# A change to a kernel

A Trainium2 kernel in raw Bass. Each change is traced through the code before it is run; then its result is given, and at the end why.

## The inputs

From the reference program:

~~~python
kernel_name = 'mk_gnn_preln_d2_gnn_r32_5f2463'
~~~

The reference program's inputs, by name, type and shape:

~~~text
x: float32 [3125, 128]
src: int32 [103125]
dst: int32 [103125]
edge_weight: float32 [103125]
L0_gnn_W_S_w: float32 [128, 128]
L0_gnn_W_S_b: float32 [128]
L0_gnn_W_N_w: float32 [128, 128]
L0_gnn_W_N_b: float32 [128]
L1_gnn_Wq: float32 [128, 128]
L1_gnn_bq: float32 [128]
L1_gnn_Wk: float32 [128, 128]
L1_gnn_bk: float32 [128]
L1_gnn_Wv: float32 [128, 128]
L1_gnn_bv: float32 [128]
L1_gnn_Ws: float32 [128, 128]
L1_gnn_bs: float32 [128]
~~~

## The kernel

This version passes the check below. Parts that the changes do not touch are left out, as marked.

~~~python
import math
from contextlib import ExitStack
import numpy as np
import concourse.bass as bass
from concourse import mybir
ALU = mybir.AluOpType
ACT = mybir.ActivationFunctionType
AX = mybir.AxisListType.X
F32 = mybir.dt.float32
BF16 = mybir.dt.bfloat16
I32 = mybir.dt.int32
P = 128
N = 3125
D = 128
E = 103125
NT = -(-N // P)
NP = NT * P
EPS = 1e-5
CHUNK = 256
NCH = -(-E // CHUNK)
EP = NCH * CHUNK
EC = EP // P
PAD_NODE = 1 << 20
TAIL = P
SLOTS = P
WORDS = 5
W_KEY, W_LO, W_W = 0, 1, 2
QN = 32
NQ = NP // (2 * QN)
NB = -(-NQ // 4)
NW = NB
WG = [(0, 2), (2, 3), (5, 3), (8, 3), (11, 2)]
LN_ACT = 17
LN_DVE = NT - LN_ACT
KEYS = 2 * NT
GP = 8
PW = 1024 // GP
TWO = 2
BLOCKS = 4
HOTS = BLOCKS + 1
NG = QN // GP
FIELDS = 5
F_KEY, F_LO, F_W = 0, 1, 2
assert sum(n for _, n in WG) == NW
assert EC * P == EP and NQ % 2 == 0 and 2 * KEYS <= PW
TINY = 2.0 ** -60
EULER = math.e
STEEP = 2.0 ** 60
FLOOR = 2.0 ** 60
PC = [(a, min(4, NT - a)) for a in range(0, NT, 4)]
NPC = len(PC)
TURNS = (((0, 1, 2), (3, 4), (5, 6), ()), ((0, 1), (2, 3), (4,), (5, 6)))
SUMS = ((None, 0, 1, 2), (3, 4, 5, 6))
ADDS = (((4, 5), (6, None)), ((0, 1), (2, 3)))
SLOTS0 = 2 * NG
assert NPC < SLOTS0 and NPC % 2 == 1 and NT % 2 == 1
HC = 5
NC = NT // HC
CW = HC * P
assert NC * HC == NT
SG = [(0, 7), (7, 6), (13, 6), (19, 6)]
NSG = len(SG)
LIFT = 1
LIFTED = SG[LIFT][0] * P
RING = 4
LOOP_FROM, LOOPS = 3, (NT - 4) // RING
LOOP_TO = LOOP_FROM + LOOPS * RING
STEPS = NT + 3
assert sum(n for _, n in SG) == NT and NSG % 2 == 0 and LOOP_TO < NT
TG = [(a, min(4, NT - a)) for a in range(0, NT, 4)]
FD = 640
NF = NP // FD
FH = FD // 2
def build_gnn(nc, x, dst, dst_next, dst_far, dst_rows, samples, src, edge_weight, ids, consts, slow_iota,
              ws_t, wn_t, wq, wk, wv, wskip, b_s, b_n, bq, bk, bv, b_skip, out):
    outer = ExitStack()
    with outer:
        def sem(name):
            return outer.enter_context(nc.semaphore(name))
        def sb(stack, name, shape, dt=F32):
            return stack.enter_context(nc.sbuf_tensor(name, shape, dt))
        records = nc.dram_tensor("records", (EP + TAIL, WORDS), F32).ap()
        gt = nc.dram_tensor("gt", (NT, P, NT, P), F32).ap()
        wt = nc.dram_tensor("wt", (NT, P, NT, P), F32).ap()
        bank = [outer.enter_context(nc.psum_tensor(f"bank{i}", [P, 2, 512], F32)) for i in range(4)]
        def ps(i):
            return bank[i // 2][:, i % 2, :]
        xs = sb(outer, "xs", [P, NT, D])
# ... lines 89 to 104 left out
        WS_, WN_, WQ_, WK_, WV_, WX_ = range(6)
# ... lines 106 to 144 left out
        s_hnev = sem("s_hnev")
        def end_stage(eng, k):
            eng.drain().then_inc(stage_end, 1)
            eng.wait_ge(stage_end, 5 * (k - 1))
        def start_slow(eng):
            eng.drain().then_inc(slow_start, 1)
            eng.wait_ge(slow_start, 5)
# ... lines 152 to 187 left out
        win32 = win[:].rearrange("p k (e f) -> p k e f", f=WORDS)
        s1.close()
        s2 = ExitStack()
        oh_lo = sb(s2, "oh_lo", [P, 2, QN // TWO, P, TWO], BF16)
        oh_key = sb(s2, "oh_key", [P, 2, QN // TWO, BLOCKS * KEYS, TWO], BF16)
        gst0 = sb(s2, "gst0", [P, NT, P])
        wst0 = sb(s2, "wst0", [P, P * NT])
        gst1 = sb(s2, "gst1", [P, NT, P])
        wst1 = sb(s2, "wst1", [P, P * NT])
        gst, wst = (gst0, gst1), (wst0, wst1)
        wsb1 = sb(s2, "wsb1", [P, NP])
        wsb = (qT, wsb1)
        past_gl = sb(s2, "past_gl", [P, P * 4])
        xn = sb(s2, "xn", [P, 2, HC, D])
        hc = sb(s2, "hc", [P, CW])
        stats = sb(s2, "stats", [P, HC, 6])
        mv = sb(s2, "mv", [P, HC, 2])
        ln_c = sb(s2, "ln_c", [P, 2, 2, HC])
        s2.close()
        s2f = ExitStack()
        f_dst = sb(s2f, "f_dst", [P, EC])
        f_src = sb(s2f, "f_src", [P, EC])
        f_w = sb(s2f, "f_w", [P, EC])
        f_i = sb(s2f, "f_i", [P, 2, EC], I32)
        f_dnum = sb(s2f, "f_dnum", [P, FD])
# ... lines 213 to 225 left out
        vals = sb(s34, "vals", [P, NT, D + 1])
        turned, l0_ev, l0_mm, l0_add = (sem(n) for n in ("turned", "l0_ev", "l0_mm", "l0_add"))
        fs_wl = [sem("fs_wl0"), sem("fs_wl1")]
        ln_step, xn_scaled, xn_ready, ln_std, ln_inv, ln_done, xn_turned, hc_ready = (
            sem(n) for n in ("ln_step", "xn_scaled", "xn_ready", "ln_std", "ln_inv", "ln_done", "xn_turned", "hc_ready"))
        k_mm, q_mm, v_mm, skip_mm, proj_a, proj_v, s_qb = (
            sem(n) for n in ("k_mm", "q_mm", "v_mm", "skip_mm", "proj_a", "proj_v", "s_qb"))
        s4 = ExitStack()
        mx = sb(s4, "mx", [P, P])
        mcol = sb(s4, "mcol", [P, 1])
        diag = sb(s4, "diag", [P, P])
        mbc = sb(s4, "mbc", [P, 2, P])
        rden = sb(s4, "rden", [P, 2, 1])
        pre = sb(s4, "pre", [P, 2, D])
        pos = sb(s4, "pos", [P, 2, D])
        neg = sb(s4, "neg", [P, 2, D])
        res = sb(s4, "res", [P, 2, D])
        sm = sb(s4, "sm", [P, RING, NT * P])
        gl_sb = sb(s4, "gl_sb", [P, RING, NT * P])
        s4.close()
        s34.close()
        absent = hv[:].bitcast(BF16).rearrange("p t f -> p (t f)").rearrange("p (k c) -> p k c", k=2)
        gl = [sem(f"gl{k}") for k in range(RING)]
        absent_ready, lifted = sem("absent_ready"), sem("lifted")
        s_ready, masked, mx_ready, mt_ready, m_ready, dg_ready, mb_ready, mbc_ready = (
            sem(n) for n in ("s_ready", "masked", "mx_ready", "mt_ready", "m_ready", "dg_ready", "mb_ready", "mbc_ready"))
        sub_done, exp_done, num_ready, rd_ready, pre_ready = (
            sem(n) for n in ("sub_done", "exp_done", "num_ready", "rd_ready", "pre_ready"))
        pos_ready, pos_step, elu_exp, out_ready = (sem(n) for n in ("pos_ready", "pos_step", "elu_exp", "out_ready"))
        out_st = [sem("out_st0"), sem("out_st1")]
        block = outer.enter_context(nc.Block())
        def score_bank(g):
            return bank[g % 2][:].rearrange("p a b -> p (a b)")
        def live(t):
            return not isinstance(t, int) or 0 <= t < NT
        def window_field(b, f):
            return xin[:, b, :] if f == F_KEY else win4[:, b, :, 2 * (W_LO + f - F_LO) + 1]
        def pair(i):
            return bank[i][:].rearrange("p a b -> p (a b)")
        @block.sync
        def _(sp):
            sp.dma_start(ctab[:], consts).then_inc(s_const, 16)
            sp.dma_start(nid[:], ids).then_inc(s_const, 16)
            sp.dma_start(src_i[:], src.rearrange("(p c) -> p c", p=P)).then_inc(s_src, 16)
            sp.dma_start(w_in[:], edge_weight.rearrange("(p c) -> p c", p=P)).then_inc(s_w, 16)
            sp.dma_start(dst_i[:], dst.rearrange("(p c) -> p c", p=P)).then_inc(s_dst, 16)
# ... lines 272 to 281 left out
            for i, b in enumerate((b_n, bv, b_skip, b_s)):
                sp.dma_start(brow[:, i, :], b.rearrange("(a f) -> a f", a=1).to_broadcast([P, D])).then_inc(s_wts, 16)
            for s, n in ((groups, 2 * NG), (evacs, 4), (st[0], 16), (st[1], 16), (turned, NPC + 1), (l0_ev, 2),
                         (l0_mm, 2 * NPC), (l0_add, NPC + 2), (masked, 2), (num_ready, RING), (mbc_ready, 1), (sub_done, 2 * NSG),
# ... lines 286 to 295 left out
            def load_w(t, v):
                tile = sp.snap(t) if not isinstance(t, int) else t
                sp.wait_ge(turned, NPC * t + 1)
                sp.dma_start(wst[v][:],
                             wt[bass.ds(tile, 1), :, :, :].rearrange("b p h n -> (b p) (h n)")).then_inc(fs_wl[v], 16)
            with sp.If(fast):
                def store_tile(i, v):
                    tile = sp.snap(i * 2 + v)
                    sp.wait_ge(evacs, 4 + (i * 2 + v + 1) * (4 * NG))
                    sp.dma_start(gt[bass.ds(tile, 1), :, :, :].rearrange("b p h n -> (b p) (h n)"),
                                 gst[v][:].rearrange("p h n -> p (h n)")).then_inc(st[v], 16)
# ... lines 307 to 325 left out
                                f_g[:, k, :].rearrange("p (b n) -> p b n", n=P)).then_inc(fs_st, 16)
                        sp.wait_ge(fs_st, (c * NT + h) * 32 + 32)
                        sp.sem_inc(fs_free, 1)
                with sp.Fori(0, NT // 2) as i:
                    load_w(i * 2, 0)
                    load_w(i * 2 + 1, 1)
                load_w(NT - 1, 0)
            end_stage(sp, 2)
            def load_g(t, v):
                tile = t if isinstance(t, int) else sp.snap(t)
                if not isinstance(t, int) or t >= RING:
                    sp.wait_ge(masked, 2 + (t - RING + 1) * NSG)
                sp.dma_start(gl_sb[:, v, :], gt[bass.ds(tile, 1), :, :, :].rearrange("b p h n -> (b p) (h n)")).then_inc(gl[v], 16)
            for t in range(RING):
                load_g(t, t)
            end_stage(sp, 3)
            def store_rows(t, u):
                sp.wait_ge(out_ready, 2 + t + 1)
                if isinstance(t, int):
                    rows = min(P, N - t * P)
                    sp.dma_start(out[t * P:t * P + rows, :], res[0:rows, u, :]).then_inc(out_st[u], 16)
                else:
                    sp.dma_start(out[bass.ds(sp.snap(t * P), P), :], res[:, u, :]).then_inc(out_st[u], 16)
            load_g(RING, 0)
            with sp.Fori(0, (NT - 5) // RING) as i:
# ... lines 351 to 358 left out
        def _(pool):
            pool.dma_start(samp_f[:], samples.to_broadcast([P, NCH])).then_inc(s_samp, 16)
            pool.memset(xs[:, NT - 1, :], 0.0).then_inc(s_x0, 1)
            pool.memset(ones[:], 1.0).then_inc(s_init, 1)
# ... lines 363 to 366 left out
            for g, (a, n) in enumerate(WG):
                pool.wait_ge(s_idx, g + 1)
                for k in range(a, a + n):
                    pool.indirect_dma_start(chunk[:, k, :], None, dst_rows,
                                            bass.IndirectOffsetOnAxis(first_i[:, k:k + 1], 0)).then_inc(s_chunk[g], 16)
            pool.wait_ge(s_flag, 1)
            fast = pool.value_load(flag[0:1, 0:1], min_val=0, max_val=1)
            def neighbour_features():
                pool.wait_ge(s_wts, 16 * 12)
                for n, (a, k) in enumerate(TG):
                    pool.wait_ge(s_hnev, n + 1)
                    pool.tensor_tensor(hv[:, a:a + k, :], hv[:, a:a + k, :], brow[:, 0:1, :].to_broadcast([P, k, D]),
                                       ALU.add).then_inc(s_hvb, 1)
            with pool.If(fast):
                pool.wait_ge(s_recst, 32)
                for g, (a, n) in enumerate(WG):
                    pool.wait_ge(s_start, g + 1)
                    for k in range(a, a + n):
                        pool.indirect_dma_start(win[:, k, :], None, records,
                                                bass.IndirectOffsetOnAxis(start_i[:, k:k + 1], 0)).then_inc(s_win[g], 16)
                neighbour_features()
            with pool.Else():
                neighbour_features()
                start_slow(pool)
            end_stage(pool, 2)
            pool.memset(vals[:, :, D:D + 1], 1.0)
            for d in range(NC):
                pool.wait_ge(ln_done, d + 1)
                if d >= 2:
                    pool.wait_ge(xn_turned, d - 1)
                inv, shift = (ln_c[:, d % 2, r, :].unsqueeze(2).to_broadcast([P, HC, D]) for r in range(2))
                pool.tensor_tensor(xn[:, d % 2, :, :], xs[:, d * HC:(d + 1) * HC, :], inv, ALU.mult).then_inc(xn_scaled, 1)
                pool.wait_ge(xn_scaled, d + 1)
                pool.tensor_tensor(xn[:, d % 2, :, :], xn[:, d % 2, :, :], shift, ALU.add).then_inc(xn_ready, 1)
            end_stage(pool, 3)
            def subtract_max(t, v):
                pool.wait_ge(mbc_ready, 1 + t + 1)
                for a, n in SG:
                    part = sm[:, v, a * P:(a + n) * P].rearrange("p (h d) -> p h d", d=P)
                    pool.tensor_tensor(part, part, mbc[:, v % 2:v % 2 + 1, :].to_broadcast([P, n, P]),
                                       ALU.subtract).then_inc(sub_done, 1)
            def elu_rows(t, u, uses):
                pool.wait_ge(pos_ready, t + 1)
                pool.wait_ge(out_st[u], 16 * uses + 16)
                pool.tensor_tensor(res[:, u, :], pos[:, u, :],
                                   xs[:, bass.ds(t, 1), :].rearrange("p t f -> p (t f)"), ALU.add).then_inc(pos_step, 1)
                pool.wait_ge(pos_step, t + 1)
                pool.wait_ge(elu_exp, 3 * t + 3)
                pool.tensor_tensor(res[:, u, :], res[:, u, :], neg[:, u, :], ALU.add).then_inc(out_ready, 1)
            def pool_step(t, v, uses):
                if live(t - 1):
                    subtract_max(t - 1, (v - 1) % RING)
                if live(t - 3):
                    elu_rows(t - 3, (v - 3) % 2, uses)
# ... lines 421 to 428 left out
        def _(act):
            act.wait_ge(s_w, 16)
            nc.scalar.activation(w_in[:], w_in[:], ACT.Exp, scale=-1.0).then_inc(s_ewx, 1)
            act.wait_ge(s_split, 1)
            nc.scalar.copy(rec[:, :, W_LO], src_lo[:]).then_inc(s_rec, 1)
# ... lines 434 to 436 left out
            act.wait_ge(s_const, 32)
            nc.scalar.copy(lo_tab[:], ctab[:, 0:P].unsqueeze(2).to_broadcast([P, P, TWO])).then_inc(s_tab, 1)
            nc.scalar.copy(key_tab[:], ctab[:, 2 * P:2 * P + KEYS].unsqueeze(2).to_broadcast([P, KEYS, TWO])).then_inc(s_tab, 1)
            act.wait_ge(s_init, 5)
            act.wait_ge(s_x, 32)
# ... lines 442 to 451 left out
            act.wait_ge(s_lnd, 2)
            nc.scalar.activation(rstd[:], rstd[:], ACT.Sqrt, bias=eps_col[:, 0:1], scale=1.0 / D).then_inc(s_std, 1)
            act.wait_ge(s_flag, 1)
            fast = act.value_load(flag[0:1, 0:1], min_val=0, max_val=1)
            def normalise(n):
                a, k = TG[n]
                for t in range(a, a + k):
                    ins = nc.scalar.activation(kt3[:, t, :], xs[:, t, :], ACT.Relu, bias=nmean[:, t:t + 1],
                                               scale=mean[:, t:t + 1])
                ins.then_inc(s_xn, 1)
            def copy_turned(n):
                a, k = TG[n]
                act.wait_ge(s_tp, n + 1)
                nc.scalar.copy(hT[:, a * P:(a + k) * P], ps(n % 2)[:, 0:k * P]).then_inc(s_hT, 1)
            def act_features(from_, to):
                for n in range(from_, to):
                    if n < len(TG):
                        normalise(n)
                    if n >= 1:
                        copy_turned(n - 1)
            def act_neighbours(from_, to):
                for n in range(from_, to):
                    a, k = TG[n]
                    act.wait_ge(s_hn, n + 1)
                    nc.scalar.copy(hv[:, a:a + k, :].rearrange("p t f -> p (t f)"), ps(6 + n % 2)[:, 0:k * D]).then_inc(s_hnev, 1)
            def take_windows(from_, to):
                for b in range(WG[from_][0], sum(WG[to - 1])):
                    act.wait_ge(s_xt, b + 1)
                    nc.scalar.copy(xt[:, :, b * P:(b + 1) * P],
                                   ps(4 + b % 2).bitcast(BF16)[:, 0:FIELDS * P].rearrange("p (f n) -> p f n", f=FIELDS)
                                   ).then_inc(s_xtev, 1)
            def act_piece(s, w, j, q):
                a, n = PC[j][0], PC[j][1] * P
                at = (w + j) % 2
                act.wait_ge(turned, NPC + 1 + NPC * s + j + 1)
                act.wait_ge(l0_mm, NPC * (q + 1) + j + 1)
                nc.scalar.copy(wsb[w][:, a * P:a * P + n], ps(4 + at)[:, 0:n]).then_inc(l0_ev, 1)
            act.wait_ge(s_ln, 3)
            act.wait_ge(s_wts, 16 * 12)
            with act.If(fast):
                def evacuate(t, v, uses, j):
                    u, g = j // NG, j % NG
                    if j == 0:
                        act.wait_ge(st[v], uses * 16 + 16)
                        act.wait_ge(turned, NPC * t + 1)
                    act.wait_ge(groups, 2 * NG + t * SLOTS0 + j + 1)
                    cells = pair(g % 2).rearrange("p (j c) -> p j c", c=PW)
                    node = u * 2 * QN + g * 2 * GP
                    counts = cells[:, :, 0:KEYS].rearrange("p j (s h) -> p h j s", s=2)
                    place = gst[v][:, :, node:node + 2 * GP].rearrange("p h (j s) -> p h j s", s=2)
                    nc.scalar.activation(place, counts, ACT.Ln, bias=tiny_col[:, 0:1], scale=EULER).then_inc(evacs, 1)
                    sums = wst[v][:, node * NT:(node + 2 * GP) * NT].rearrange("p (j c) -> p j c", c=KEYS)
                    nc.scalar.copy(sums, cells[:, :, KEYS:2 * KEYS]).then_inc(evacs, 1)
                def act_tile(t, v, uses, p):
                    for j in range(SLOTS0):
                        evacuate(t, v, uses, j)
                        if isinstance(t, int) and t == 0 and j == 3:
                            act_neighbours(4, len(TG))
                            take_windows(1, 3)
                        if isinstance(t, int) and t == 0 and j == 7:
                            take_windows(3, 5)
                        if p is not None and j % 2 == 1:
                            for piece in TURNS[v][j // 2]:
                                act_piece(t - 1, 1 - v, piece, p)
# ... lines 516 to 527 left out
            with act.Else():
# ... lines 529 to 531 left out
                act.wait_ge(fs_load, 64)
                nc.scalar.activation(f_w[:], f_w[:], ACT.Exp, scale=-1.0).then_inc(fs_exp, 1)
                with act.Fori(0, NF) as c:
                    with act.Fori(0, NT) as h:
                        act.wait_ge(fs_mm, c * NT + h + 1)
                        act.wait_ge(fs_free, c * NT + h + 1)
                        for a in range(2):
                            nc.scalar.activation(f_g[:, 0, a * FH:(a + 1) * FH], ps(a)[:, 0:FH], ACT.Ln,
                                                 bias=tiny_col[:, 0:1], scale=EULER).then_inc(fs_ev, 1)
                            nc.scalar.copy(f_g[:, 1, a * FH:(a + 1) * FH], ps(2 + a)[:, 0:FH]).then_inc(fs_ev, 1)
                def act_turn(s, w):
                    for j in range(NPC):
                        act_piece(s, w, j, s - 1)
                with act.Fori(0, NT // 2) as i:
                    act_turn(i * 2, 0)
                    act_turn(i * 2 + 1, 1)
                act_turn(NT - 1, 0)
            end_stage(act, 2)
            def root(d):
                act.wait_ge(ln_step, d * 3 + 3)
                nc.scalar.activation(ln_c[:, d % 2, 0, :], mv[:, :, 1], ACT.Sqrt, bias=eps_col[:, 0:1]).then_inc(ln_std, 1)
            def mark_absent(t, v, turn):
                act.wait_ge(gl[v], turn * 16 + 16)
                if not isinstance(t, int) or t >= 2:
                    act.wait_ge(s_ready, (t - 1) * NSG)
                nc.scalar.activation(absent[:, v % 2, LIFTED:], gl_sb[:, v, LIFTED:], ACT.Relu, scale=-STEEP).then_inc(absent_ready, 1)
            root(0)
            root(1)
            act.wait_ge(s_qb, 1)
            for d in range(NC):
                cols = slice(d * CW, (d + 1) * CW)
                act.wait_ge(xn_turned, d + 1)
                nc.scalar.activation(hc[:], pair(1)[:, 0:CW], ACT.Relu).then_inc(hc_ready, 1)
                act.wait_ge(k_mm, d + 1)
                nc.scalar.activation(kT[:, cols], pair(2)[:, 0:CW], ACT.Identity, bias=bcol[:, 1:2]).then_inc(proj_a, 1)
                act.wait_ge(q_mm, d + 1)
                nc.scalar.activation(qT[:, cols], pair(0)[:, 0:CW], ACT.Identity, bias=bcol[:, 2:3],
                                     scale=float(D) ** -0.5).then_inc(proj_a, 1)
                if d + 2 < NC:
                    root(d + 2)
                if d in (1, 3):
                    mark_absent(d // 2, d // 2, 0)
            end_stage(act, 3)
            def act_step(t, v, turn):
                if not live(t - 1) and live(t + 2):
                    mark_absent(t + 2, (v + 2) % RING, turn + (v + 2) // RING)
                if live(t - 1):
                    w, s = (v - 1) % RING, t - 1
                    act.wait_ge(mb_ready, s + 1)
                    act.wait_ge(sub_done, s * NSG + NSG)
                    nc.scalar.copy(mbc[:, w % 2, :], ps(7)[:, 0:P]).then_inc(mbc_ready, 1)
                    for g, (a, n) in enumerate(SG):
                        act.wait_ge(sub_done, 2 * NSG + s * NSG + g + 1)
                        part = sm[:, w, a * P:(a + n) * P]
                        nc.scalar.activation(part, part, ACT.Exp).then_inc(exp_done, 1)
                        if g == NSG - 2 and live(t + 2):
                            mark_absent(t + 2, (v + 2) % RING, turn + (v + 2) // RING)
                if live(t - 3):
                    d, part = t - 3, neg[:, (v - 3) % 2, :]
                    act.wait_ge(pre_ready, 2 + d + 1)
                    act.wait_ge(out_ready, d + 1)
                    nc.scalar.activation(part, pre[:, (v - 3) % 2, :], ACT.Relu, scale=-1.0).then_inc(elu_exp, 1)
                    nc.scalar.activation(pos[:, (v - 3) % 2, :], pre[:, (v - 3) % 2, :], ACT.Relu).then_inc(pos_ready, 1)
                    act.wait_ge(elu_exp, 3 * d + 1)
                    nc.scalar.activation(part, part, ACT.Exp, scale=-1.0).then_inc(elu_exp, 1)
                    act.wait_ge(elu_exp, 3 * d + 2)
                    nc.scalar.activation(part, part, ACT.Identity, bias=-1.0).then_inc(elu_exp, 1)
            for t in range(LOOP_FROM):
                act_step(t, t % RING, t // RING)
# ... lines 601 to 606 left out
        def _(dve):
            steps = [0]
            def step(ins):
                ins.then_inc(v_step, 1)
                steps[0] += 1
                dve.wait_ge(v_step, steps[0])
            V = nc.vector
            dve.wait_ge(s_samp, 16)
            dve.wait_ge(s_const, 32)
            def look_up(g):
                a, n = WG[g]
                for k in range(a, a + n):
                    last = V.tensor_scalar(junk[:, k - a, 0:NCH], samp_f[:], nid[:, 0, k:k + 1], 0.0, ALU.is_lt, ALU.add,
                                           accum_out=cnt[:, k:k + 1])
                    steps[0] += 1
                    last.then_inc(v_step, 1)
                dve.wait_ge(v_step, steps[0])
                step(V.tensor_scalar(first[:, a:a + n], cnt[:, a:a + n], -1.0, 0.0, ALU.add, ALU.max))
                V.tensor_copy(first_i[:, a:a + n], first[:, a:a + n]).then_inc(s_idx, 1)
            def count_chunks(g):
                a, n = WG[g]
                dve.wait_ge(s_chunk[g], 16 * n)
                for k in range(a, a + n):
                    last = V.tensor_scalar(junk[:, k - a, 0:CHUNK], chunk[:, k, :], nid[:, 0, k:k + 1], 0.0, ALU.is_lt,
                                           ALU.add, accum_out=cnt2[:, k:k + 1])
                    steps[0] += 1
                    last.then_inc(v_step, 1)
                dve.wait_ge(v_step, steps[0])
                step(V.scalar_tensor_tensor(out=start_f[:, a:a + n], in0=first[:, a:a + n], scalar=float(CHUNK),
                                            in1=cnt2[:, a:a + n], op0=ALU.mult, op1=ALU.add))
                V.tensor_copy(start_i[:, a:a + n], start_f[:, a:a + n]).then_inc(s_start, 1)
# ... lines 638 to 653 left out
            V.scalar_tensor_tensor(out=rec[:, :, W_KEY], in0=dst_i[:], scalar=float(NT), in1=src_hi[:], op0=ALU.mult,
                                   op1=ALU.add).then_inc(s_recw, 1)
            look_up(3)
            step(V.tensor_scalar(odd_i[:], dst_i[:], 1, None, ALU.bitwise_or))
# ... lines 658 to 667 left out
            dve.wait_ge(s_badsum, 1)
            V.tensor_scalar(flag[:], ps(6)[0:1, 0:1], 0.5, None, ALU.is_lt).then_inc(s_flag, 1)
            dve.wait_ge(s_x, 32)
            for t in range(LN_DVE):
# ... lines 672 to 687 left out
            def open_windows(g):
                a, n = WG[g]
                dve.wait_ge(s_win[g], 16 * n)
                blocks = slice(a, a + n)
                V.tensor_tensor(xin[:, blocks, :], win32[:, blocks, :, W_KEY],
                                nid[:, 1, blocks].unsqueeze(2).to_broadcast([P, n, SLOTS]), ALU.subtract).then_inc(s_xin, 1)
            dve.wait_ge(s_flag, 1)
            fast = dve.value_load(flag[0:1, 0:1], min_val=0, max_val=1)
            def add_sum(q, j, first=False):
                a, n = PC[j]
                dve.wait_ge(l0_mm, 2 * NPC + NPC * q + j + 1)
                part, rows = ps(6 + j % 2)[:, 0:n * P], kt3[:, a:a + n, :]
                if first:
                    V.tensor_tensor(rows, part.rearrange("p (t f) -> p t f", f=D),
                                    brow[:, 3:4, :].to_broadcast([P, n, D]), ALU.add).then_inc(l0_add, 1)
                else:
                    dve.wait_ge(l0_add, 3 + NPC * q + j)
                    flat = kT[:, a * P:(a + n) * P]
                    V.tensor_tensor(flat, flat, part, ALU.add).then_inc(l0_add, 1)
            def tiles(d):
                return slice(d * HC, (d + 1) * HC)
            def rows_in(i):
                return pair(i)[:, 0:CW].rearrange("p (t f) -> p t f", f=D)
            def statistics(d):
                flat = xs[:, tiles(d), :].rearrange("p t f -> p (t f)")
                V.scalar_tensor_tensor(out=flat, in0=kT[:, d * CW:(d + 1) * CW], scalar=0.0, in1=flat, op0=ALU.max,
                                       op1=ALU.add).then_inc(ln_step, 1)
                dve.wait_ge(ln_step, d * 3 + 1)
                for j in range(HC):
                    ins = V.bn_stats(stats[:, j, :], xs[:, d * HC + j, :])
                ins.then_inc(ln_step, 1)
                dve.wait_ge(ln_step, d * 3 + 2)
                for j in range(HC):
                    ins = V.bn_aggr(mv[:, j, :], stats[:, j, :])
                ins.then_inc(ln_step, 1)
            def inverse(d):
                inv, shift = (ln_c[:, d % 2, r, :] for r in range(2))
                if d >= 2:
                    dve.wait_ge(xn_ready, d - 1)
                dve.wait_ge(ln_std, d + 1)
                V.reciprocal(inv, inv).then_inc(ln_inv, 1)
                dve.wait_ge(ln_inv, d + 1)
                V.scalar_tensor_tensor(out=shift, in0=mv[:, :, 0], scalar=-1.0, in1=inv, op0=ALU.mult,
                                       op1=ALU.mult).then_inc(ln_done, 1)
            def dve_last_tile(q):
                for j in range(NPC):
                    add_sum(q, j)
                    if j == 3:
                        dve.wait_ge(l0_add, NPC + 2 + NPC * q + 2)
                        statistics(0)
            with dve.If(fast):
                def quad(t, v, u, p, first=False):
                    q = t * 2 + u
                    dve.wait_ge(groups, (q + 1) * NG)
                    def along(f, n):
                        row = xt[:, f, bass.ds(q * QN, QN)].rearrange("p (m i) -> p m i", i=TWO)
                        return row.unsqueeze(2).to_broadcast([P, QN // TWO, n, TWO])
                    def table(tab, n):
                        return tab[:].unsqueeze(1).to_broadcast([P, QN // TWO, n, TWO])
                    def block(b):
                        return oh_key[:, u, :, b * KEYS:(b + 1) * KEYS, :]
                    V.tensor_tensor(block(0), along(F_KEY, KEYS), table(key_tab, KEYS), ALU.is_equal).then_inc(onehot, 1)
                    early, late = ADDS[v][u] if p is not None else (None, None)
                    if early is not None:
                        add_sum(p, early, first)
                    V.tensor_tensor(oh_lo[:, u, :, :, :], along(F_LO, P), table(lo_tab, P), ALU.is_equal).then_inc(onehot, 1)
                    if late is not None:
                        add_sum(p, late, first)
                    dve.wait_ge(onehot, (t * 2 + u) * HOTS + 1)
                    for w in range(3):
                        V.tensor_tensor(block(1 + w), block(0), along(F_W + w, KEYS), ALU.mult).then_inc(onehot, 1)
                def dve_tile(t, v, p, first=False):
                    quad(t, v, 0, p, first)
                    quad(t, v, 1, p, first)
# ... lines 762 to 783 left out
            with dve.Else():
# ... lines 785 to 791 left out
                def next_numbers(t, by):
                    V.tensor_scalar(t[:], t[:], float(by), None, ALU.add).then_inc(fs_num, 1)
                    dve.wait_ge(fs_num, 1)
                    dve.sem_clear(fs_num)
                with dve.Fori(0, NF):
                    with dve.Fori(0, NT):
                        with dve.Fori(0, EC) as t:
                            dve.wait_ge(fs_used, 1)
                            dve.sem_clear(fs_used)
                            V.tensor_scalar(f_oh[:], f_snum[:], f_src[:, bass.ds(t, 1)], None, ALU.is_equal).then_inc(fs_oh, 1)
                            V.tensor_scalar(f_od[:, 0, :], f_dnum[:], f_dst[:, bass.ds(t, 1)], None,
                                            ALU.is_equal).then_inc(fs_oh, 1)
                            V.tensor_scalar(f_od[:, 1, :], f_dnum[:], f_dst[:, bass.ds(t, 1)], f_w[:, bass.ds(t, 1)],
                                            ALU.is_equal, ALU.mult).then_inc(fs_oh, 1)
                        next_numbers(f_snum, P)
                    next_numbers(f_snum, -NP)
                    next_numbers(f_dnum, FD)
                for j in range(NPC):
                    add_sum(0, j, first=True)
                with dve.Fori(1, NT - 1) as s:
                    for j in range(NPC):
                        add_sum(s, j)
                dve_last_tile(NT - 1)
            end_stage(dve, 2)
            V.tensor_scalar(bcol[:, 2:3], bcol[:, 0:1], float(D) ** -0.5, None, ALU.mult).then_inc(s_qb, 1)
            inverse(0)
            statistics(1)
            for d in range(NC):
                if d + 1 < NC:
                    inverse(d + 1)
                if d + 2 < NC:
                    statistics(d + 2)
                dve.wait_ge(v_mm, d + 1)
                V.tensor_tensor(vals[:, tiles(d), 0:D], rows_in(3), brow[:, 1:2, :].to_broadcast([P, HC, D]),
                                ALU.add).then_inc(proj_v, 1)
                dve.wait_ge(skip_mm, d + 1)
                V.tensor_tensor(hT3[:, tiles(d), :], rows_in(3), brow[:, 2:3, :].to_broadcast([P, HC, D]),
                                ALU.add).then_inc(proj_v, 1)
            end_stage(dve, 3)
            def mask(t, v, g):
                a, n = SG[g]
                dve.wait_ge(s_ready, t * NSG + g + 1)
                if g < LIFT:
                    dve.wait_ge(lifted, t * LIFT + g + 1)
                V.tensor_tensor(sm[:, v, a * P:(a + n) * P], score_bank(g)[:, 0:n * P],
                                gl_sb[:, v, a * P:(a + n) * P], ALU.add).then_inc(masked, 1)
            def lift(t, v, turn, g):
                part = gl_sb[:, v, SG[g][0] * P:(SG[g][0] + SG[g][1]) * P]
                if g == 0:
                    dve.wait_ge(gl[v], turn * 16 + 16)
                V.scalar_tensor_tensor(out=part, in0=part, scalar=STEEP, in1=part, op0=ALU.mult, op1=ALU.min).then_inc(lifted, 1)
            def dve_step(t, v, turn):
                now, before, three = live(t), live(t - 1), live(t - 3)
                u3 = (v - 3) % 2
                if now:
                    dve.wait_ge(gl[v], turn * 16 + 16)
                    dve.wait_ge(num_ready, t + 1)
                    mask(t, v, 0)
                if live(t + 1):
                    lift(t + 1, (v + 1) % RING, turn + (v + 1) // RING, 0)
                if before:
                    dve.wait_ge(mt_ready, t)
                    V.tensor_reduce(mcol[:], ps(6)[:, 0:P], AX, ALU.max).then_inc(m_ready, 1)
                if before:
                    dve.wait_ge(m_ready, t)
                    V.tensor_scalar(diag[:], ident[:], mcol[:, 0:1], -0.5 * FLOOR, ALU.mult, ALU.max).then_inc(dg_ready, 1)
                if three:
                    dve.wait_ge(num_ready, RING + t - 2)
                    V.tensor_scalar(rden[:, u3, :], ps(4 + u3)[:, D:D + 1], 0.5, None, ALU.max).then_inc(rd_ready, 1)
                if now:
                    mask(t, v, 1)
                if three:
                    dve.wait_ge(rd_ready, 2 * (t - 3) + 1)
                    V.reciprocal(rden[:, u3, :], rden[:, u3, :]).then_inc(rd_ready, 1)
                if now:
                    mask(t, v, 2)
                if three:
                    dve.wait_ge(rd_ready, 2 * (t - 3) + 2)
                    dve.wait_ge(out_ready, t - 3 + 1)
                    V.scalar_tensor_tensor(out=pre[:, u3, :], in0=ps(4 + u3)[:, 0:D], scalar=rden[:, u3, :],
                                           in1=hT[:, bass.ds((t - 3) * P, P)], op0=ALU.mult,
                                           op1=ALU.add).then_inc(pre_ready, 1)
                if now:
                    mask(t, v, 3)
                if now:
                    dve.wait_ge(masked, 2 + (t + 1) * NSG)
                    V.tensor_reduce(mx[:], sm[:, v, :].rearrange("p (h d) -> p d h", d=P), AX, ALU.max).then_inc(mx_ready, 1)
            for g in range(LIFT):
                lift(0, 0, 0, g)
            for t in range(LOOP_FROM):
                dve_step(t, t % RING, 0)
            with dve.Fori(0, LOOPS) as i:
                for k in range(RING):
                    dve_step(i * RING + LOOP_FROM + k, (LOOP_FROM + k) % RING, i + (LOOP_FROM + k) // RING)
            for t in range(LOOP_TO, STEPS):
                dve_step(t, t % RING, t // RING)
        @block.tensor
        def _(pe):
            T = nc.tensor
# ... lines 891 to 898 left out
            def turn_features(from_, to):
                for n in range(from_, to):
                    a, k = TG[n]
                    pe.wait_ge(s_xn, n + 1)
                    if n >= 2:
                        pe.wait_ge(s_hT, n - 1)
                    for j in range(k):
                        ins = T.transpose(ps(n % 2)[:, j * P:(j + 1) * P], kt3[:, a + j, :], ident[:])
                    ins.then_inc(s_tp, 1)
            def turn_windows(from_, to):
                for g in range(from_, to):
                    a, n = WG[g]
                    pe.wait_ge(s_xin, g + 1)
                    for b in range(a, a + n):
                        if b >= 2:
                            pe.wait_ge(s_xtev, b - 1)
                        for f in range(FIELDS):
                            ins = T.transpose(ps(4 + b % 2).bitcast(BF16)[:, f * P:(f + 1) * P], window_field(b, f), ident_b[:])
                        ins.then_inc(s_xt, 1)
            def pe_neighbours(from_, to):
                pe.wait_ge(s_wts, 16 * 12)
                for n in range(from_, to):
                    a, k = TG[n]
                    pe.wait_ge(s_hT, n + 1)
                    if n >= 2:
                        pe.wait_ge(s_hnev, n - 1)
                    for j in range(k):
                        ins = T.matmul(ps(6 + n % 2)[:, j * D:(j + 1) * D], hT[:, (a + j) * P:(a + j + 1) * P], wts[:, WN_, :],
                                       start=True, stop=True)
                    ins.then_inc(s_hn, 1)
            def pe_turn(s, w, j, by_node):
                a, n = PC[j]
                at = (w + j) % 2
                pe.wait_ge(l0_ev, NPC * s + j + 1)
                for h in range(n):
                    if by_node:
                        tile = wst[w][:].rearrange("p (n h) -> p n h", h=NT)[:, :, a + h]
                    else:
                        tile = wst[w][:, (a + h) * P:(a + h + 1) * P]
                    ins = T.transpose(ps(4 + at)[:, h * P:(h + 1) * P], tile, ident[:])
                ins.then_inc(turned, 1)
            def pe_sum(q, j, parts, first=False):
                a, k = PC[j]
                if first and j == 0:
                    pe.wait_ge(s_hnev, len(TG))
                    pe.wait_ge(s_hvb, len(TG))
                pe.wait_ge(l0_add, NPC + 2 + NPC * q + max(j - 1, 0))
                for s, w in parts:
                    pe.wait_ge(l0_ev, 2 + NPC * s + j + 1)
                for h in range(k):
                    cols = slice((a + h) * P, (a + h + 1) * P)
# ... lines 950 to 971 left out
                def pe_pair(p, j, first=False):
                    pe_sum(p, j, [(p * 2, 0), (p * 2 + 1, 1)], first)
                def pe_turns(s, w, pieces):
                    for j in pieces:
                        if j == 0:
                            pe.wait_ge(evacs, 4 + (s + 1) * 2 * SLOTS0)
                        pe_turn(s, w, j, True)
# ... lines 979 to 1015 left out
                def edge_column(first, tiles_before=None):
                    pe.wait_ge(fs_oh, 3)
                    pe.sem_clear(fs_oh)
                    if first:
                        pe.wait_ge(fs_ev, tiles_before * 4 + 4)
                    for k in range(2):
                        for a in range(2):
                            ins = T.matmul(ps(2 * k + a)[:, 0:FH], f_oh[:], f_od[:, k, a * FH:(a + 1) * FH], start=first,
                                           stop=False, skip_group_check=True)
                    ins.then_inc(fs_used, 1)
# ... lines 1026 to 1031 left out
                def pe_tile_slow(s, w, uses, first=False):
                    pe.wait_ge(fs_wl[w], uses * 16 + 16)
                    for j in range(NPC + 1):
                        if j < NPC:
                            pe_turn(s, w, j, False)
                        if j >= 1:
                            pe_sum(s, j - 1, [(s, w)], first)
# ... lines 1039 to 1045 left out
            def across(i, w, done):
                for a, n in ((0, 4 * P), (4 * P, CW - 4 * P)):
                    ins = T.matmul(pair(i)[:, a:a + n], wts[:, w, :], hc[:, a:a + n], start=True, stop=True)
                ins.then_inc(done, 1)
            def down(i, w, done):
                for j in range(HC):
                    ins = T.matmul(pair(i)[:, j * D:(j + 1) * D], hc[:, j * P:(j + 1) * P], wts[:, w, :], start=True, stop=True)
                ins.then_inc(done, 1)
# ... lines 1054 to 1061 left out
                    pe.wait_ge(proj_v, d * 2)
                across(2, WK_, k_mm)
                down(3, WV_, v_mm)
                across(0, WQ_, q_mm)
                pe.wait_ge(proj_v, d * 2 + 1)
                down(3, WX_, skip_mm)
            end_stage(pe, 3)
            def scores(t, v, g):
                a, n = SG[g]
                if g == LIFT:
                    pe.wait_ge(absent_ready, t + 1)
                pe.wait_ge(masked, t * NSG + g + 1)
                for b, e in ((0, 4), (4, n)):
                    if g >= LIFT:
                        T.matmul(score_bank(g)[:, b * P:e * P], minus_b[:], absent[:, v % 2, (a + b) * P:(a + e) * P],
                                 start=True, stop=False, skip_group_check=True)
                    for j in range(b, e):
                        ins = T.matmul(score_bank(g)[:, j * P:(j + 1) * P], kT[:, (a + j) * P:(a + j + 1) * P],
                                       qT[:, bass.ds(t * P, P)], start=g < LIFT, stop=True, skip_group_check=True)
                ins.then_inc(s_ready, 1)
            def values(t, v, g):
                a, n = SG[g]
                pe.wait_ge(exp_done, t * NSG + g + 1)
                if g == 0:
                    pe.wait_ge(pre_ready, t + 1)
                for h in range(a, a + n):
                    ins = T.matmul(ps(4 + v % 2)[:, 0:D + 1], sm[:, v, h * P:(h + 1) * P], vals[:, h, :], start=h == 0,
                                   stop=h == NT - 1)
                if g == NSG - 1:
                    ins.then_inc(num_ready, 1)
            def pe_step(t, v):
                now, before, two = live(t), live(t - 1), live(t - 2)
                following = live(t + 1)
                if before:
                    pe.wait_ge(mx_ready, t)
                    T.transpose(ps(6)[:, 0:P], mx[:], ident[:]).then_inc(mt_ready, 1)
                if now:
                    scores(t, v, 2)
                    scores(t, v, 3)
                if before:
                    pe.wait_ge(dg_ready, t)
                    pe.wait_ge(mbc_ready, t)
                    T.matmul(ps(7)[:, 0:P], ones[:], diag[:], start=True, stop=True).then_inc(mb_ready, 1)
                if two:
                    values(t - 2, (v - 2) % RING, 0)
# ... lines 1107 to 1123 left out
def _layout(a, pad, value):
    return np.concatenate([a, np.full((pad,) + a.shape[1:], value, a.dtype)])
def kernel(x, src, dst, edge_weight, L0_gnn_W_S_w, L0_gnn_W_S_b, L0_gnn_W_N_w, L0_gnn_W_N_b, L1_gnn_Wq, L1_gnn_bq,
# ... lines 1127 to 1158 left out
    args = {k: nc.dram_tensor(f"in_{k}", v.shape, mybir.dt.from_np(v.dtype), kind="ExternalInput").ap()
            for k, v in arrays.items()}
    out = nc.dram_tensor("out_0", (N, D), F32, kind="ExternalOutput").ap()
# ... lines 1162 to 1165 left out
~~~

## The check

Each version is built for the chip and then run in the instruction-level simulator with its race detector on. The run must end, and the outputs must be finite and agree with the reference within bounds. A version can fail by a data race, a semaphore race, a deadlock, NaN or inf, wrong values, a read of memory that it has not written, or a refusal by the build. The simulator fills memory that was never written with NaN and refuses most reads of bytes that still belong to an earlier tile.

## Change 1, to the kernel above

~~~diff
--- before.py
+++ after.py
@@ -6,6 +6,7 @@
 ALU = mybir.AluOpType
 ACT = mybir.ActivationFunctionType
 AX = mybir.AxisListType.X
+AXY = mybir.AxisListType.XY
 F32 = mybir.dt.float32
 BF16 = mybir.dt.bfloat16
 I32 = mybir.dt.int32
@@ -49,7 +50,7 @@
 FLOOR = 2.0 ** 60
 PC = [(a, min(4, NT - a)) for a in range(0, NT, 4)]
 NPC = len(PC)
-TURNS = (((0, 1, 2), (3, 4), (5, 6), ()), ((0, 1), (2, 3), (4,), (5, 6)))
+TURNS = (((0, 1), (2, 3), (4, 5), (6,)), ((0, 1), (2, 3), (4, 5), (6,)))
 SUMS = ((None, 0, 1, 2), (3, 4, 5, 6))
 ADDS = (((4, 5), (6, None)), ((0, 1), (2, 3)))
 SLOTS0 = 2 * NG
@@ -58,15 +59,16 @@
 NC = NT // HC
 CW = HC * P
 assert NC * HC == NT
-SG = [(0, 7), (7, 6), (13, 6), (19, 6)]
+SG = [(0, 6), (6, 6), (12, 6), (18, 8)]
+NTP = NT + 1
 NSG = len(SG)
-LIFT = 1
+LIFT = 2
 LIFTED = SG[LIFT][0] * P
 RING = 4
 LOOP_FROM, LOOPS = 3, (NT - 4) // RING
 LOOP_TO = LOOP_FROM + LOOPS * RING
 STEPS = NT + 3
-assert sum(n for _, n in SG) == NT and NSG % 2 == 0 and LOOP_TO < NT
+assert sum(n for _, n in SG) == NTP and all(n % 2 == 0 for _, n in SG) and NSG % 2 == 0 and LOOP_TO < NT
 TG = [(a, min(4, NT - a)) for a in range(0, NT, 4)]
 FD = 640
 NF = NP // FD
@@ -197,7 +199,7 @@
         gst, wst = (gst0, gst1), (wst0, wst1)
         wsb1 = sb(s2, "wsb1", [P, NP])
         wsb = (qT, wsb1)
-        past_gl = sb(s2, "past_gl", [P, P * 4])
+        past_gl = sb(s2, "past_gl", [P, P * 12])
         xn = sb(s2, "xn", [P, 2, HC, D])
         hc = sb(s2, "hc", [P, CW])
         stats = sb(s2, "stats", [P, HC, 6])
@@ -240,13 +242,13 @@
         pos = sb(s4, "pos", [P, 2, D])
         neg = sb(s4, "neg", [P, 2, D])
         res = sb(s4, "res", [P, 2, D])
-        sm = sb(s4, "sm", [P, RING, NT * P])
-        gl_sb = sb(s4, "gl_sb", [P, RING, NT * P])
+        sm = sb(s4, "sm", [P, RING, NTP * P])
+        gl_sb = sb(s4, "gl_sb", [P, RING, NTP * P])
         s4.close()
         s34.close()
         absent = hv[:].bitcast(BF16).rearrange("p t f -> p (t f)").rearrange("p (k c) -> p k c", k=2)
         gl = [sem(f"gl{k}") for k in range(RING)]
-        absent_ready, lifted = sem("absent_ready"), sem("lifted")
+        absent_ready, lifted, pad_ready = sem("absent_ready"), sem("lifted"), sem("pad_ready")
         s_ready, masked, mx_ready, mt_ready, m_ready, dg_ready, mb_ready, mbc_ready = (
             sem(n) for n in ("s_ready", "masked", "mx_ready", "mt_ready", "m_ready", "dg_ready", "mb_ready", "mbc_ready"))
         sub_done, exp_done, num_ready, rd_ready, pre_ready = (
@@ -256,6 +258,8 @@
         block = outer.enter_context(nc.Block())
         def score_bank(g):
             return bank[g % 2][:].rearrange("p a b -> p (a b)")
+        def twos(v, a, n):
+            return sm[:, v, a * P:(a + n) * P].rearrange("p (k d i) -> p k d i", d=P, i=2)
         def live(t):
             return not isinstance(t, int) or 0 <= t < NT
         def window_field(b, f):
@@ -335,7 +339,7 @@
                 tile = t if isinstance(t, int) else sp.snap(t)
                 if not isinstance(t, int) or t >= RING:
                     sp.wait_ge(masked, 2 + (t - RING + 1) * NSG)
-                sp.dma_start(gl_sb[:, v, :], gt[bass.ds(tile, 1), :, :, :].rearrange("b p h n -> (b p) (h n)")).then_inc(gl[v], 16)
+                sp.dma_start(gl_sb[:, v, 0:NT * P], gt[bass.ds(tile, 1), :, :, :].rearrange("b p h n -> (b p) (h n)")).then_inc(gl[v], 16)
             for t in range(RING):
                 load_g(t, t)
             end_stage(sp, 3)
@@ -388,9 +392,7 @@
             with pool.Else():
                 neighbour_features()
                 start_slow(pool)
-            end_stage(pool, 2)
-            pool.memset(vals[:, :, D:D + 1], 1.0)
-            for d in range(NC):
+            def normalise_chunk(d):
                 pool.wait_ge(ln_done, d + 1)
                 if d >= 2:
                     pool.wait_ge(xn_turned, d - 1)
@@ -398,13 +400,19 @@
                 pool.tensor_tensor(xn[:, d % 2, :, :], xs[:, d * HC:(d + 1) * HC, :], inv, ALU.mult).then_inc(xn_scaled, 1)
                 pool.wait_ge(xn_scaled, d + 1)
                 pool.tensor_tensor(xn[:, d % 2, :, :], xn[:, d % 2, :, :], shift, ALU.add).then_inc(xn_ready, 1)
+            normalise_chunk(0)
+            end_stage(pool, 2)
+            pool.memset(vals[:, :, D:D + 1], 1.0)
+            pool.memset(gl_sb[:, :, NT * P:NTP * P], -FLOOR).then_inc(pad_ready, 1)
+            for d in range(1, NC):
+                normalise_chunk(d)
             end_stage(pool, 3)
             def subtract_max(t, v):
                 pool.wait_ge(mbc_ready, 1 + t + 1)
                 for a, n in SG:
-                    part = sm[:, v, a * P:(a + n) * P].rearrange("p (h d) -> p h d", d=P)
-                    pool.tensor_tensor(part, part, mbc[:, v % 2:v % 2 + 1, :].to_broadcast([P, n, P]),
-                                       ALU.subtract).then_inc(sub_done, 1)
+                    part = twos(v, a, n)
+                    top = mbc[:, v % 2, :].unsqueeze(1).unsqueeze(3).to_broadcast([P, n // 2, P, 2])
+                    pool.tensor_tensor(part, part, top, ALU.subtract).then_inc(sub_done, 1)
             def elu_rows(t, u, uses):
                 pool.wait_ge(pos_ready, t + 1)
                 pool.wait_ge(out_st[u], 16 * uses + 16)
@@ -546,16 +554,16 @@
                     act_turn(i * 2, 0)
                     act_turn(i * 2 + 1, 1)
                 act_turn(NT - 1, 0)
-            end_stage(act, 2)
             def root(d):
                 act.wait_ge(ln_step, d * 3 + 3)
                 nc.scalar.activation(ln_c[:, d % 2, 0, :], mv[:, :, 1], ACT.Sqrt, bias=eps_col[:, 0:1]).then_inc(ln_std, 1)
+            root(0)
+            end_stage(act, 2)
             def mark_absent(t, v, turn):
                 act.wait_ge(gl[v], turn * 16 + 16)
                 if not isinstance(t, int) or t >= 2:
                     act.wait_ge(s_ready, (t - 1) * NSG)
-                nc.scalar.activation(absent[:, v % 2, LIFTED:], gl_sb[:, v, LIFTED:], ACT.Relu, scale=-STEEP).then_inc(absent_ready, 1)
-            root(0)
+                nc.scalar.activation(absent[:, v % 2, LIFTED:], gl_sb[:, v, LIFTED:NT * P], ACT.Relu, scale=-STEEP).then_inc(absent_ready, 1)
             root(1)
             act.wait_ge(s_qb, 1)
             for d in range(NC):
@@ -735,6 +743,10 @@
                     if j == 3:
                         dve.wait_ge(l0_add, NPC + 2 + NPC * q + 2)
                         statistics(0)
+                    if j == NPC - 2:
+                        inverse(0)
+                dve.wait_ge(l0_add, NPC + 2 + NPC * q + 3)
+                statistics(1)
             with dve.If(fast):
                 def quad(t, v, u, p, first=False):
                     q = t * 2 + u
@@ -814,8 +826,6 @@
                 dve_last_tile(NT - 1)
             end_stage(dve, 2)
             V.tensor_scalar(bcol[:, 2:3], bcol[:, 0:1], float(D) ** -0.5, None, ALU.mult).then_inc(s_qb, 1)
-            inverse(0)
-            statistics(1)
             for d in range(NC):
                 if d + 1 < NC:
                     inverse(d + 1)
@@ -827,14 +837,17 @@
                 dve.wait_ge(skip_mm, d + 1)
                 V.tensor_tensor(hT3[:, tiles(d), :], rows_in(3), brow[:, 2:3, :].to_broadcast([P, HC, D]),
                                 ALU.add).then_inc(proj_v, 1)
+            V.memset(score_bank(NSG - 1)[:, (NT - SG[-1][0]) * P:SG[-1][1] * P], 0.0).then_inc(pad_ready, 1)
             end_stage(dve, 3)
             def mask(t, v, g):
                 a, n = SG[g]
                 dve.wait_ge(s_ready, t * NSG + g + 1)
                 if g < LIFT:
                     dve.wait_ge(lifted, t * LIFT + g + 1)
-                V.tensor_tensor(sm[:, v, a * P:(a + n) * P], score_bank(g)[:, 0:n * P],
-                                gl_sb[:, v, a * P:(a + n) * P], ALU.add).then_inc(masked, 1)
+                V.tensor_tensor(twos(v, a, n).rearrange("p k d i -> p k i d"),
+                                score_bank(g)[:, 0:n * P].rearrange("p (k i d) -> p k i d", d=P, i=2),
+                                gl_sb[:, v, a * P:(a + n) * P].rearrange("p (k i d) -> p k i d", d=P, i=2),
+                                ALU.add).then_inc(masked, 1)
             def lift(t, v, turn, g):
                 part = gl_sb[:, v, SG[g][0] * P:(SG[g][0] + SG[g][1]) * P]
                 if g == 0:
@@ -871,11 +884,15 @@
                     V.scalar_tensor_tensor(out=pre[:, u3, :], in0=ps(4 + u3)[:, 0:D], scalar=rden[:, u3, :],
                                            in1=hT[:, bass.ds((t - 3) * P, P)], op0=ALU.mult,
                                            op1=ALU.add).then_inc(pre_ready, 1)
+                if live(t + 1):
+                    for g in range(1, LIFT):
+                        lift(t + 1, (v + 1) % RING, turn + (v + 1) // RING, g)
                 if now:
                     mask(t, v, 3)
                 if now:
                     dve.wait_ge(masked, 2 + (t + 1) * NSG)
-                    V.tensor_reduce(mx[:], sm[:, v, :].rearrange("p (h d) -> p d h", d=P), AX, ALU.max).then_inc(mx_ready, 1)
+                    V.tensor_reduce(mx[:], twos(v, 0, NTP).rearrange("p k d i -> p d k i"), AXY, ALU.max).then_inc(mx_ready, 1)
+            dve.wait_ge(pad_ready, 2)
             for g in range(LIFT):
                 lift(0, 0, 0, g)
             for t in range(LOOP_FROM):
@@ -1071,7 +1088,7 @@
                 if g == LIFT:
                     pe.wait_ge(absent_ready, t + 1)
                 pe.wait_ge(masked, t * NSG + g + 1)
-                for b, e in ((0, 4), (4, n)):
+                for b, e in ((0, 4), (4, min(n, NT - a))):
                     if g >= LIFT:
                         T.matmul(score_bank(g)[:, b * P:e * P], minus_b[:], absent[:, v % 2, (a + b) * P:(a + e) * P],
                                  start=True, stop=False, skip_group_check=True)
@@ -1084,8 +1101,9 @@
                 pe.wait_ge(exp_done, t * NSG + g + 1)
                 if g == 0:
                     pe.wait_ge(pre_ready, t + 1)
-                for h in range(a, a + n):
-                    ins = T.matmul(ps(4 + v % 2)[:, 0:D + 1], sm[:, v, h * P:(h + 1) * P], vals[:, h, :], start=h == 0,
+                for h in range(a, min(a + n, NT)):
+                    weights = twos(v, h - h % 2, 2).rearrange("p k d i -> p (k d) i")[:, :, h % 2]
+                    ins = T.matmul(ps(4 + v % 2)[:, 0:D + 1], weights, vals[:, h, :], start=h == 0,
                                    stop=h == NT - 1)
                 if g == NSG - 1:
                     ins.then_inc(num_ready, 1)
~~~

### Trace

1. Hunks in order.
 - `AXY` name added.
 - `TURNS`: both parities become (0,1),(2,3),(4,5),(6,).
 - `SG` = (0,6),(6,6),(12,6),(18,8); `NTP` = 26; `LIFT` = 2, so `LIFTED` = 1536.
 - `past_gl` 512 to 1536 floats; `sm`, `gl_sb` rows 3200 to 3328 floats; new semaphore `pad_ready`; view `twos`.
 - `load_g` writes columns 0:3200.
 - `normalise_chunk(0)`, `root(0)`, `inverse(0)`, `statistics(1)` move before `end_stage(…, 2)`.
 - Pool fills the `gl_sb` pad; DVE fills the PSUM pad (bank[1], columns 896:1024).
 - `subtract_max`, `mask`, the max reduce and `values` use the paired layout of `sm`.
 - A second lift; `scores` and `values` stop at tile 25.

2. Overlay of `xn` on `gl_sb`. Old bytes of `sm` and `gl_sb`: 4·3200·4 = 51200 each; new 4·3328·4 = 53248 each. The end of `gl_sb` moves by 4096. `past_gl` grows by 1024·4 = 4096, so `xn`, `hc`, `stats`, `mv`, `ln_c` move by the same 4096. The relative margin is unchanged, while stage 3 loads `gl_sb` and reads `xn`. Where `s34` starts is left out, so the absolute margin cannot be formed; the difference is exact.

3. Space. The live peak grows by 4096 bytes in whichever stack is taller. The outer tensors (lines 89 to 104) are partly left out, so the total cannot be formed. This remains a small residual risk.

4. `TURNS`, can ACT and PE block each other? `act_piece` waits `l0_mm >= NPC*(q+1)+j+1`; with 2·NPC initial counts that is sum j of the previous pair. Odd tile step: sums 3,4,5,6 sit at indices 0..3, and piece 5 moves to index 2, where sum 5 also sits. ACT at slot 5 has done `evacuate` 0..5 before that wait, so PE groups 6 and 7, whose banks need evacuations 4 and 5, are not blocked. `pe_turn` 5 needs evacuation of piece 3, whose sum is at index 0. Sum 5 needs adds 0..3; add 3 is the `late` one of `quad(t, 1)`, which waits only for `groups` of the previous tile plus sum 3. No cycle appears. Even step: sums 0,1,2 at indices 1,2,3 need pieces turned at indices 0,0,1. The `evacuate` wait `turned >= NPC*t+1` asks for all of tile t-2, whose piece 6 is turned at the end of tile t-1. The exact placement inside `pe_tile` is left out.

5. Hoisted layer norm: does `inverse(0)` deadlock? In `dve_last_tile(q)`, statistics(0) runs at j = 3 and raises `ln_step` to 3; at j = 5, after add 5, DVE waits `ln_std >= 1`. ACT reaches `root(0)` after its last piece, which needs sum 6 of pair q-1, already added by DVE, and `turned` for piece 6 of the last tile. PE sum (q,5) needs adds 0..3, and turn 6 needs evacuation of piece 4. Neither needs add 6. ACT gets through, then DVE does.

6. `statistics(1)` reads tiles 5 to 9: pieces (4..7) and (8..11), adds 1 and 2. The wait `NPC + 2 + NPC*q + 3` covers adds 0,1,2. It overwrites `mv` after root(0) was waited for and after the shift in `inverse(0)` read it, in the same DVE order as before. Pool's chunk 0 waits `ln_done >= 1`, which follows the `xs` update through `ln_step`, `ln_std`. `xn` lies beyond the stage 2 tensors in `s2`. PE reads it later. Closed.

7. Who writes the pads? Pool writes `gl_sb[:, :, 3200:3328]` after `end_stage(pool, 2)`; the DMA writes 0:3200 only, so the bytes are disjoint. DVE writes columns 896:1024 of bank[1] after `skip_mm >= 5`. That matmul depends on `hc`, so ACT's last read of `pair(1)` and PE's transposes into it are over. PE then only ends the stage. `pad_ready >= 2` equals all increments there are. Closed on both the race and the semaphore side.

8. Does the PSUM zero survive? Group 1 writes columns 0:768, group 3 writes 0:512 and 512:896. Neither writes 896:1024. `start=True` in the same bank clears bits, and the Trainium skill's PSUM page states that the data stay and VectorE can read them. The pad is therefore still 0 at step 24. Starts stay sound: the absent matmul over 4..7 opens one 2 KiB bank, and the following score matmuls accumulate on it. Groups 0 and 1 use one `start=True` matmul per tile.

9. Lift counts. Prologue gives `lifted` = 2. Step t issues g = 0 then g = 1 for t+1, so mask(t,g) at `t*2+g+1` is exact (t = 1: 3 and 4; t = 24: 49 and 50). The g = 1 lift relies on the `gl` wait made earlier in the same step. It writes 768:1536; ACT's `mark_absent` reads 1536:3200, so no overlap. PE waits `absent_ready` at g = 2, the first group using it. `load_g` reuse waits for all four masks, and masks 2 and 3 follow ACT's read.

10. Layout. `mask` writes element (k,d,i) at k·256+2d+i from source (k,i,d): tile 2k+i, column d. All groups start even, so pairs never cross groups. The output has three free dimensions, as `quad` operands have; one input is in PSUM, one in SBUF. The subtraction broadcasts `mbc` over k and i on Pool, all SBUF. The reduce view is p,d,k,i with XY, giving [P,128]. `values` for h = 24 takes `twos(v, 24, 2)`, index 0, at 3072+2d..., inside 3328; for h = 23 it takes pair 22, index 1. The weights have step 2 in fp32, within TensorE's free-dimension steps.

11. Values. Pad = 0 - 2^60. An isolated node gets a maximum of about -2^60 instead of a lower number, but `diag` is floored at -2^59, so every exponent is hugely negative and exp gives 0; `rden` uses max(.,0.5). For other nodes the pad never wins. Pad weights are not used in `values`. Lifted group 1 gives about -41.6·2^60 for absent edges, and min keeps the positive values for present ones. All finite.

12. Slot reuse of `sm`: mask(t) still waits `num_ready >= t+1`, that is values(t-4). `sub_done` and `exp_done` remain four per tile, with initial counts unchanged because NSG stays 4.

13. Weighing: no printed line yields a fault. The riskiest new access is the read of the PSUM pad in mask(t,3), closed by `V.memset(score_bank(NSG - 1)…)` and by all matmuls stopping at column 896. Left over are the unseen SBUF total and PE placement of turns and sums. The forecast is a pass.

Verdict before the run: it passes the check (chance of passing: 82 in 100).

### Result

The version passed the check. It also gave the right result on a Trainium2 chip.

## Why change 1 passed

A near version failed with a data race:

~~~text
RaceCondition: Single-core race (core 0)
READ(xn) without proper synchronization with prior op WRITE(gl_sb) which is Pool instruction #49, but this READ is only synchronized with Pool instructions through #47.
Prior Instruction I-499 :  PL Memset out=[dt.float32@gl_sb_set+3200:[[13312, 128], [3328, 4], [1, 128]]] mode=Const constant=3716153344  update:S[pad_ready]++1
Current Instruction I-5969 :  PE Matmult wait:S[xn_ready]>=1 out=[dt.float32@bank1_set:[[1024, 128], [1, 128]]] in=[dt.float32@ident_set:[[128, 128], [1, 128]], dt.float32@xn_set:[[1280, 128], [1, 128]]] start_tensor_calc=True stop_tensor_calc=True is_transpose=True tile_size=(128, 128) tile_position=(0, 0) 
~~~

From that version to this one:

~~~diff
--- before.py
+++ after.py
@@ -200,5 +200,5 @@
         wsb1 = sb(s2, "wsb1", [P, NP])
         wsb = (qT, wsb1)
-        past_gl = sb(s2, "past_gl", [P, P * 4])
+        past_gl = sb(s2, "past_gl", [P, P * 12])
         xn = sb(s2, "xn", [P, 2, HC, D])
         hc = sb(s2, "hc", [P, CW])
~~~

The riskiest place is an address overlay. `xn` sits in `s2`; `gl_sb` sits in `s4`, which is laid out over the space of the closed `s2`. The change hoists `normalise_chunk(0)` above `end_stage(pool, 2)`, and after that stage Pool runs `pool.memset(gl_sb[:, :, NT * P:NTP * P], -FLOOR)`. PE then transposes `xn` for chunk 0, waiting only on `xn_ready`, so nothing orders it after the memset. Only disjoint addresses keep this right.

`sm` and `gl_sb` each grow by 4·128 floats, so the end of `gl_sb` moves by 1024 floats, 4096 bytes. `past_gl` grows from `P * 4` to `P * 12`, also 1024 floats, and pushes `xn` up equally.

The near version kept `P * 4`. Its message names the pair: Memset I-499, Pool instruction #49, on `gl_sb`, against Matmult I-5969 reading `xn` after `S[xn_ready]>=1`, synchronized with Pool only through #47. The overlapping pad is likely that of slot 3, at the tail of `gl_sb`. A PE wait on `pad_ready` would not have preserved the data there, because the fill follows the chunk 0 write in Pool's program; a Pool wait for the transposes before the fill would have kept chunk 0, but chunk 2 writes the same half of `xn` later and would have destroyed the pad (neither was run). The rule, from the code and the message: tensors of closed stacks can share bytes, so data that are live at the same time need disjoint addresses; an ordering wait is enough only where one use ends before the other begins.

The trace in hindsight. The forecast was right. Step 2 decided it: "move by the same 4096" recounts correctly, with 2·4·128·4 = 4096 bytes on one side and 1024·4 = 4096 on the other. Step 7 closed the pad write against the DMA and left the `xn` overlap to step 2, whose absolute margin rested on left-out lines. The passing run settles that doubt, the SBUF total of step 3 and the turn placement inside `pe_tile` in step 4, for this configuration. The chip result agrees.

To carry over. When tensors in a reused stack grow and work on the overlaid stack is hoisted across the stage boundary, recompute in bytes how far each end and start moves, and check that any spacer such as `past_gl` grew by the sum over all enlarged tensors.
